# A change to a kernel

A Trainium2 kernel in raw Bass. Each change is traced through the code before it is run; then its result is given, and at the end why.

## The inputs

The reference program's inputs, by name, type and shape:

~~~text
L0_attn_x: float32 [4, 512, 128]
L0_attn_Wqa: float32 [128, 64]
L0_attn_Wqb: float32 [64, 128]
L0_attn_Wkva: float32 [128, 32]
L0_attn_Wkvb: float32 [32, 64]
L0_attn_Wout: float32 [128, 128]
L0_attn_bout: float32 [128]
L0_ffn_wi: float32 [512, 128]
L0_ffn_bi: float32 [512]
L0_ffn_wo: float32 [128, 512]
L0_ffn_bo: float32 [128]
L0_ffn_lora_A: float32 [8, 16, 128]
L0_ffn_lora_B: float32 [8, 512, 16]
L0_ffn_gate_w: float32 [8, 128]
L0_ffn_gate_b: float32 [8]
~~~

## The kernel

This version passes the check below. Parts that the changes do not touch are left out, as marked.

~~~python
from contextlib import ExitStack
import concourse.bass as bass
from concourse import mybir
ALU = mybir.AluOpType
ACT = mybir.ActivationFunctionType
AX = mybir.AxisListType
F32 = mybir.dt.float32
BF16 = mybir.dt.bfloat16
P = 128
LN_EPS = 1e-5
MASKED = -1e30
SLOTS = 8
MAX_ROW = 48
NPOS = 11
# ... lines 15 to 21 stand in the diff
HIDDEN_AT = [(2, 7), (2, 8), (3, 1), (3, 2)]
DOWN_AT = [(3, 3), (3, 4), (3, 5), (3, 6)]
SETUP_IDENT = 3
# ... lines 25 to 43 left out
def bass_preln_attention_moe_lora(nc: bass.Bass, x, w_q, w_kv, w_big, rows, tables, y):
    B, _, T, E = x.shape
    S = T * P
    D = 8
    H = E // D
    G = 4
    HG = H // G
    HK = H + G
    QL = w_q.shape[0]
    KVL = w_kv.shape[0]
    NE = 8
    R = P // NE
    FC = 4
    QKV = (HK + G) * D
    SCALE = float(D) ** -0.5
    assert S == 512 and E == P and HG == 4 and T == 4
    with ExitStack() as ctx:
        def sb(name, shape, dt=F32):
            return ctx.enter_context(nc.sbuf_tensor(name, shape, dt))
        def sem(name):
            return ctx.enter_context(nc.semaphore(name))
# ... lines 65 to 68 left out
        wi_t = wbig[:, o:o + FC * P].rearrange("p (c f) -> p c f", c=FC); o += FC * P
        lb_t = wbig[:, o:o + FC * P].rearrange("p (c f) -> p c f", c=FC); o += FC * P
        wo_t = wbig[:, o:o + FC * P].rearrange("p (c d) -> p c d", c=FC); o += FC * P
        la_gate_t = wbig[:, o:o + P + NE]; o += P + NE
        wout = wbig[:, o:o + P]; o += P
        bi = wbig[:, o:o + FC]; o += FC
# ... lines 75 to 80 left out
        wqkv = sb("wqkv", [P, QKV])
        neg_bi = sb("neg_bi", [P, FC])
        out_const = sb("out_const", [P, E])
        ident_f = sb("ident_f", [P, P])
# ... lines 85 to 92 left out
        xn1 = sb("xn1", [P, T, E])
        xn1_t = sb("xn1_t", [P, S])
# ... lines 95 to 103 left out
        q_t = sb("q_t", [P, G, 2, S], BF16)
        k_t = sb("k_t", [P, G, 2, S], BF16)
# ... lines 106 to 109 left out
        max_t = sb("max_t", [6, 2, S], BF16)
# ... lines 111 to 113 left out
        att = sb("att", [P, T, H, D])
        x_res = sb("x_res", [P, T, E])
        x_bias = sb("x_bias", [P, T, E])
        att_t = sb("att_t", [P, S])
        x1 = sb("x1", [P, T, E])
# ... lines 119 to 122 left out
        xn2 = sb("xn2", [P, T, E])
        xn2_t = sb("xn2_t", [P, S])
# ... lines 125 to 131 left out
        gate = sb("gate", [P, T])
# ... lines 133 to 138 left out
        u1 = sb("u1", [P, T, NE, R])
        ud = sb("ud", [P, T, NE, R])
        u1_t = sb("u1_t", [P, S])
# ... lines 142 to 149 stand in the diff
        pv_ps = ctx.enter_context(nc.psum_tensor("pv_ps", [P, S], F32))
# ... lines 151 to 156 stand in the diff
        small_in = sem("small_in")
        tab_in = sem("tab_in")
# ... lines 159 to 161 left out
        y_out = sem("y_out")
        setup = sem("setup")
        cleared = sem("cleared")
        wqkv_ps = sem("wqkv_ps")
# ... lines 166 to 171 stand in the diff
        x1_done = sem("x1_done")
        logit_read = sem("logit_read")
        u_copied = sem("u_copied")
# ... lines 175 to 177 left out
        exp_done = sem("exp_done")
        masked = sem("masked")
        pv_full = sem("pv_full")
        o_copied = sem("o_copied")
        att_done = sem("att_done")
        stats1 = sem("stats1")
        rstd1_done = sem("rstd1_done")
        xn1_done = sem("xn1_done")
        xn1t_done = sem("xn1t_done")
# ... lines 187 to 190 left out
        qt_done = sem("qt_done")
        kt_done = sem("kt_done")
# ... lines 193 to 196 left out
        att_t_done = sem("att_t_done")
        stats2 = sem("stats2")
        rstd2_done = sem("rstd2_done")
        xn2_done = sem("xn2_done")
        xn2t_done = sem("xn2t_done")
        logit_done = sem("logit_done")
        ex_done = sem("ex_done")
        hot_done = sem("hot_done")
        u_done = sem("u_done")
# ... lines 206 to 213 stand in the diff
        repeated = sem("repeated")
        c_prep = sem("c_prep")
        c_rotate = sem("c_rotate")
        c_max = sem("c_max")
        c_att = sem("c_att")
# ... lines 219 to 225 stand in the diff
            for g in range(G):
                if not (last and g >= 2):
                    jobs += [("q_t", g), ("k_t", g)]
                if g == 2 and not first:
                    jobs += [("u1_t", 0), ("ud_t", 0)]
                if g > 0 and not (last and g == 3):
                    jobs.append(("max_t", g))
                if not (first and g == 0):
                    jobs.append(("out_t", g))
# ... lines 235 to 265 stand in the diff
            return a_reader(before, 4 * b + at + {"q_t": 2, "k_t": 2, "out_t": -1, "max_t": 1}[before])
        def a_reader(name, group):
            return {"q_t": qt_done, "k_t": kt_done, "out_t": att_done, "max_t": maxt_done}[name], group + 1
        F_PREP = [["xn1_t", "qkv0", "qkv1"], []]
        F_FFN = [["xn2_t", "router0", "c0", "c0+", "c2", "c2+"],
                 ["att_t", "x1", "router1", "c1", "c1+", "c3", "c3+", "ffn"]]
        def f_bank(name):
            return 0 if name in F_PREP[0] + F_FFN[0] else 1
        def f_use(b, name):
# ... lines 275 to 284 stand in the diff
            if name in F_PREP[bank]:
# ... lines 286 to 295 stand in the diff
                return [(u_copied, b + 1)]
            if k > 0:
                return [f_reader(b, F_FFN[bank][k - 1])]
# ... lines 299 to 301 left out
        def f_reader(b, name):
            if name[0] == "c":
                if name[-1] == "+":
                    return hid_done, FC * (b + 1) + int(name[1]) + 1
# ... lines 306 to 312 stand in the diff
        def wait_apart(eng, semaphore, value):
            eng.wait_ge(semaphore, value)
            if not isinstance(value, int):
# ... lines 316 to 329 left out
        def _(sp):
            sp.dma_start(x_sb[:, :, :], x[0]).then_inc(x_in, 16)
            sp.dma_start(wq_in[:, :], w_q).then_inc(small_in, 16)
            sp.dma_start(wkv_in[:, :], w_kv).then_inc(small_in, 16)
# ... lines 334 to 342 left out
            def max_rows(n, g):
                sp.wait_ge(maxt_done, n + 1)
                for c in range(2):
                    r = 64 * c + MAX_ROW
                    sp.dma_start(q_t[r:r + 3, g, :, :], max_t[3 * c:3 * c + 3, :, :]).then_inc(max_rows_in, 16)
            def store(b):
                sp.wait_ge(y_done, b + 2)
                sp.dma_start(y[b], y_sb[:, :, :]).then_inc(y_out, 16)
            def step(b, first=False, last=False, load=True):
# ... lines 352 to 362 left out
            step(0, first=True)
            with sp.Fori(1, B - 2) as b:
# ... lines 365 to 372 stand in the diff
            for semaphore, count in HEAD_START:
                pool.sem_inc(semaphore, count)
# ... lines 375 to 381 left out
            done(nc.gpsimd.affine_select(out=ident_f[:, :], in_=ident_f[:, :], compare_op=ALU.not_equal, fill=1.0,
                                         base=0, pattern=[[-1, P]], channel_multiplier=1))
            assert n_setup == SETUP_IDENT
            def setup_others():
# ... lines 386 to 388 left out
                done(nc.gpsimd.affine_select(out=ident_b[:, :], in_=ident_b[:, :], compare_op=ALU.not_equal, fill=1.0,
                                             base=0, pattern=[[-1, P]], channel_multiplier=1))
                done(nc.gpsimd.affine_select(out=mask_b[:, :, :], in_=mask_b[:, :, :], compare_op=ALU.is_ge, fill=MASKED,
                                             base=0, pattern=[[0, HG], [-1, P]], channel_multiplier=1))
# ... lines 393 to 446 left out
            def step(b, first=False, last=False):
# ... lines 448 to 481 left out
        @block.scalar
        def _(act):
# ... lines 484 to 506 stand in the diff
                    wait_from(act, pv_full, n - 1)
                act.wait_ge(sc_full, EXP_UNITS * n + k + 1)
                nc.scalar.activation(probs[:, g % 2, k, :], sc_ps[:, k % 2, :], ACT.Exp, scale=SCALE)\
                  .then_inc(exp_done, 1)
            def o_copy(n):
                act.wait_ge(pv_full, n + 1)
                wait_from(act, att_done, n)
                nc.scalar.activation(o_sb[:, :], pv_ps[:, :], ACT.Copy).then_inc(o_copied, 1)
            def u_copy(b):
                act.wait_ge(logit_read, b + 1)
                nc.scalar.activation(u[:, :].rearrange("p (k t r) -> p k t r", k=2, t=2), router_ps[:, :, :, 0:P], ACT.Copy)\
                  .then_inc(u_copied, 1)
# ... lines 519 to 521 left out
            def repeat_mid_q(b):
                act.wait_ge(mid_done, 2 * b + 1)
                nc.scalar.activation(q_slots[:, :, 5, :], q_slots[:, :, 3, :], ACT.Copy).then_inc(repeated, 1)
            def repeat_k(b):
                act.wait_ge(parts_done, 2 * b + 2)
                nc.scalar.activation(k_slots[:, :, 1, 0:6, :], k_slots[:, :, 0, 0:6, :], ACT.Copy).then_inc(repeated, 1)
            def f_copy(b, name, out, ready):
                bank, k = f_use(b, name)
                act.wait_ge(f_full[bank], k + 1)
                nc.scalar.activation(out[:, :], f_ps[:, bank, :], ACT.Copy).then_inc(ready, 1)
            def a_copy(b, name, out):
                a_read(b + 1, name)
                nc.scalar.activation(out[:, :], a_ps[:, :], ACT.Copy).then_inc(ut_done, 1)
# ... lines 535 to 545 stand in the diff
                    f_copy(b, "xn2_t", xn2_t, xn2t_done)
                if (g, p) == (1, 6):
# ... lines 548 to 556 left out
            def step(b, first=False, last=False):
                for g in range(G):
                    n = 4 * b + g
                    for p in range(NPOS):
# ... lines 561 to 577 left out
                        if not first:
                            ffn_task(b - 1, g, p)
# ... lines 580 to 604 stand in the diff
                for t in range(T):
                    last = nc.vector.bn_stats(st[:, t, :], xs[:, t, :])
# ... lines 607 to 610 left out
                last.then_inc(ready, 1)
            def normalise(xs, mv, rs, out, tiles, ready):
# ... lines 613 to 615 left out
                if t == T - 1:
                    last.then_inc(ready, 1)
# ... lines 618 to 620 left out
            def normalise1(b, half):
                dve.wait_ge(rstd1_done, b + 1)
                wait_from(dve, xn1t_done, b)
# ... lines 624 to 639 left out
            def high_k(b):
                wait_from(dve, kt_done, 4 * b)
                nc.vector.tensor_copy(k_slots[:, :, 0, 2:5, :], rk[:, :, :].rearrange("p r (o d) -> p r o d", o=1)
                                      .to_broadcast([P, T * G, 3, D])).then_inc(high_done, 1)
# ... lines 644 to 651 left out
            def mid_k(b):
                dve.wait_ge(rest_done, 2 * b + 2)
                nc.vector.tensor_copy(k_slots[:, :, 0, 0:6:5, :], rest_k[:, :, :].rearrange("p r (o d) -> p r o d", o=1)
                                      .to_broadcast([P, T * G, 2, D])).then_inc(mid_done, 1)
# ... lines 656 to 659 left out
            def low_k(b):
                dve.wait_ge(mid_done, 2 * b + 2)
# ... lines 662 to 670 stand in the diff
                dve.wait_ge(max_full, MAX_UNITS * n + k + 1)
                if k == 0:
                    wait_from(dve, max_parts_done, n)
                src = max_ps[:, (g + k) % 2, 0:nh * width].rearrange("p (h k) -> p h k", h=nh)
                nc.vector.tensor_reduce(neg_max[:, t, h0:h0 + nh], src, AX.X, ALU.max, negate=True)\
                  .then_inc(max_done, 1)
# ... lines 677 to 688 left out
            def normalise_att(n, b, step, slot, g):
                dve.wait_ge(a_full, a_index(step, "out_t", slot) + 1)
                v = a_ps[:, :].rearrange("p (t h d) -> p t h d", t=T, h=HG)
                nc.vector.reciprocal(rcp[:, :, :], v[:, :, :, D]).then_inc(c_att, 1)
                dve.wait_ge(c_att, n + 1)
                if g == 0:
                    wait_from(dve, att_t_done, b)
                nc.vector.tensor_tensor(att[:, :, HG * g:HG * g + HG, :], v[:, :, :, 0:D],
                                        rcp[:, :, :].rearrange("p t (h o) -> p t h o", o=1)
                                        .to_broadcast([P, T, HG, D]), ALU.mult).then_inc(att_done, 1)
            def att_t_copy(b):
                bank, k = f_use(b, "att_t")
                dve.wait_ge(f_full[bank], k + 1)
                nc.vector.tensor_copy(att_t[:, :], f_ps[:, bank, :]).then_inc(att_t_done, 1)
            def residual(b):
                bank, k = f_use(b, "x1")
                dve.wait_ge(f_full[bank], k + 1)
                dve.wait_ge(bias_added, b + 1)
                dve.wait_ge(y_done, b + 1)
                nc.vector.tensor_tensor(x1[:, :, :], f_ps[:, bank, :].rearrange("p (t d) -> p t d", t=T),
                                        x_bias[:, :, :], ALU.add).then_inc(x1_done, 1)
            def stats2_of(b):
                dve.wait_ge(x1_done, b + 1)
                norm_stats(x1, st2, mv2, c_ffn, (ROUTER_CHAIN + 1) * b + 1, stats2)
            def normalise2(b, half):
                dve.wait_ge(rstd2_done, b + 1)
                normalise(x1, mv2, rstd2, xn2, range(2 * half, 2 * half + 2), xn2_done)
# ... lines 716 to 736 left out
            def router_best(b):
                dve.wait_ge(ex_done, b + 1)
                nc.vector.tensor_reduce(esum[:, :], ex[:, :, :], AX.X, ALU.add)
                for t in range(T):
                    last = nc.vector.max(out=best[:, t, :], in_=ex[:, t, :])
                link(last)
            def router_ties(b):
# ... lines 744 to 752 left out
            def router_first(b):
                linked(b, 4)
                link(nc.vector.tensor_reduce(tmax[:, :], tie1, AX.X, ALU.max))
                nc.vector.reciprocal(ersum[:, :], esum[:, :])
                linked(b, 5)
                link(nc.vector.tensor_tensor(hot1[:, :, :], tie1, over(tmax), ALU.is_equal))
            def router_others(b):
                linked(b, 6)
                link(nc.vector.scalar_tensor_tensor(out=tie2, in0=hot1[:, :, :], scalar=-2.0 * NE, in1=tie2,
                                                    op0=ALU.mult, op1=ALU.add))
                nc.vector.tensor_tensor(gate[:, :], tsum[:, :], ersum[:, :], ALU.mult)
                linked(b, 7)
                link(nc.vector.tensor_reduce(tmax[:, :], tie2, AX.X, ALU.max))
            def router_second(b):
                linked(b, 8)
                link(nc.vector.tensor_tensor(hot2[:, :, :], tie2, over(tmax), ALU.is_equal))
                linked(b, 9)
                nc.vector.tensor_tensor(hot_d[:, :, :], hot2[:, :, :], hot1[:, :, :], ALU.subtract).then_inc(hot_done, 1)
            def low_rank(b, expert):
                dve.wait_ge(u_copied, b + 1)
                if expert == 0:
                    linked(b, 6)
                else:
                    dve.wait_ge(hot_done, b + 1)
                out, hot = ((u1, hot1), (ud, hot_d))[expert]
# ... lines 778 to 800 stand in the diff
                    att_t_copy(b)
                if (g, p) == (0, 9):
# ... lines 803 to 809 left out
                if (g, p) in ROUTER_AT:
                    task, *args = ROUTER_AT[g, p]
# ... lines 812 to 820 stand in the diff
                    n = 4 * b + g
                    for p in range(NPOS):
# ... lines 823 to 850 left out
            nc.vector.memset(k_t[0:64, :, 1, :].bitcast(F32), 0.0).then_inc(cleared, 1)
            rotate_first(0)
            rotate_first(1)
            high_q(0)
            high_k(0)
# ... lines 856 to 862 stand in the diff
            nc.vector.scalar_tensor_tensor(out=out_const[:, :], in0=bo_row, scalar=2.0, in1=max_ps[:, 1, 0:E],
                                           op0=ALU.mult, op1=ALU.add).then_inc(const_done, 1)
# ... lines 865 to 871 stand in the diff
            step(0, first=True)
# ... lines 873 to 882 stand in the diff
                wait_from(pe, *a_previous(step, name, g))
            def f_write(b, name):
                for semaphore, value in f_previous(b, name):
# ... lines 886 to 917 stand in the diff
                    pe.wait_ge(qt_done, n + 1)
                    pe.wait_ge(kt_done, n + 1)
                wait_from(pe, max_done, MAX_UNITS * n + k - 1)
                bank = max_ps[:, (g + k) % 2, 0:nh * width].rearrange("p (h k) -> p h k", h=nh)
                for i in range(nh):
                    h = h0 + i
                    nc.tensor.matmul(bank[:, i, :], q_t[:, g, h // 2, t * P:(t + 1) * P], k_t[:, g, h % 2, 0:width],
                                     start=i == 0, stop=False, skip_group_check=True)
# ... lines 926 to 939 stand in the diff
                wait_from(pe, exp_done, EXP_UNITS * n + k - 1)
                for h, j, col in exp_place(k):
# ... lines 942 to 944 left out
            def weigh_values(n, b, g, k):
                j = (0, 1, 3, 2)[k]
                if k == 0:
                    wait_from(pe, o_copied, n)
                    pe.wait_ge(v_done, 2 * b + (2 if g == G - 1 else 1))
                pe.wait_ge(masked, 4 * n + k + 1)
                for h in range(HG):
                    unit, col = next((u, c) for u in range(EXP_UNITS) for hh, jj, c in exp_place(u) if (hh, jj) == (h, j))
                    last = nc.tensor.matmul(pv_ps[32 * h:32 * h + 32, j * P:S], v_aug[:, j, g, :],
                                            probs[:, g % 2, unit, col:col + S - j * P], start=k == 0, stop=k == 3,
                                            skip_group_check=True)
                if k == 3:
                    last.then_inc(pv_full, 1)
            def out_transpose(n, step, slot):
                a_write(step, "out_t", slot)
                pe.wait_ge(o_copied, n + 1)
                for t in range(T):
                    last = nc.tensor.transpose(a_ps[:, t * P:(t + 1) * P], o_sb[:, t * P:(t + 1) * P], ident_f[:, :])
                last.then_inc(a_full, 1)
            def f_transpose(b, name, src, ready, value):
                bank = f_write(b, name)
                pe.wait_ge(ready, value)
                for t in range(T):
                    last = nc.tensor.transpose(f_ps[:, bank, t * P:(t + 1) * P], src(t), ident_f[:, :])
                last.then_inc(f_full[bank], 1)
            def token_major(b, name, lhs, rhs, tiles, ready, value):
                bank = f_write(b, name)
                pe.wait_ge(ready, value)
                width = rhs.shape[1]
                for i, t in enumerate(tiles):
                    last = nc.tensor.matmul(f_ps[:, bank, i * width:(i + 1) * width], lhs[:, t * P:(t + 1) * P], rhs,
                                            start=True, stop=True)
                last.then_inc(f_full[bank], 1)
            def u_transpose(b, name, src, ready):
                a_write(b + 1, name)
                pe.wait_ge(u_done, ready)
                for t in range(T):
# ... lines 982 to 1000 stand in the diff
                    pe.wait_ge(hid_done, FC * (b + 2))
                bank, _ = f_use(b, "ffn")
                for c in range(FC):
                    last = nc.tensor.matmul(f_ps[:, bank, t * P:(t + 1) * P], hid[:, c, t * P:(t + 1) * P],
# ... lines 1005 to 1020 stand in the diff
                    u_transpose(b, "ud_t", ud, 2 * b + 2)
                for c in range(FC):
# ... lines 1023 to 1030 left out
            def step(b, first=False, last=False):
# ... lines 1032 to 1058 left out
                            ffn_task(b - 1, g, p)
            pe.wait_ge(small_in, 32)
            nc.tensor.matmul(max_ps[:, 0, 0:P], wq_in[:, 0:P], wq_in[:, P:2 * P], start=True, stop=True)
# ... lines 1062 to 1068 stand in the diff
            pe.wait_ge(big_in, 32)
            for c in range(FC):
                last = nc.tensor.matmul(max_ps[:, 1, 0:E], bi[:, c:c + 1].to_broadcast([P, P]), wo_t[:, c, :],
                                        start=c == 0, stop=c == FC - 1)
# ... lines 1073 to 1101 stand in the diff
    from concourse.bass_utils import run_bass_kernel_spmd
    w = {k: np.asarray(v) for k, v in inputs.items()}
    x = w["L0_attn_x"]
    B, S, E = x.shape
    T = S // P
    G, D = 4, 8
    H = E // D
    NE, R, _ = w["L0_ffn_lora_A"].shape
    F = w["L0_ffn_wi"].shape[0]
    FC = F // P
# ... lines 1112 to 1145 left out
~~~

## The check

Each version is built for the chip and then run in the instruction-level simulator with its race detector on. The run must end, and the outputs must be finite and agree with the reference within bounds. A version can fail by a data race, a semaphore race, a deadlock, NaN or inf, wrong values, a read of memory that it has not written, or a refusal by the build. The simulator fills memory that was never written with NaN and refuses most reads of bytes that still belong to an earlier tile.

## Change 1, to the kernel above

~~~diff
--- before.py
+++ after.py
@@ -15,7 +15,7 @@
 MAX_UNITS = 11
 EXP_UNITS = 10
 MAX_LEAD = 6
-BASE_AT = [(1, 8), (1, 7), (2, 9), (2, 10)]
+BASE_AT = [(1, 9), (1, 8), (2, 9), (2, 10)]
 FIRST_AT = [(2, 4), (2, 5), (2, 9), (2, 10)]
 RELU_AT = [(2, 5), (2, 6), (2, 10), (3, 0)]
 SECOND_AT = [(2, 6), (2, 7), (3, 0), (3, 1)]
@@ -142,8 +142,7 @@
         ud_t = sb("ud_t", [P, S])
         relu1 = sb("relu1", [P, FC, S])
         hid = sb("hid", [P, FC, S])
-        ffn = sb("ffn", [P, T, E])
-        gated = sb("gated", [P, T, E])
+        y_rest = sb("y_rest", [P, T, E])
         y_sb = sb("y_sb", [P, T, E])
         max_ps = ctx.enter_context(nc.psum_tensor("max_ps", [P, 2, S], F32))
         sc_ps = ctx.enter_context(nc.psum_tensor("sc_ps", [P, 2, S], F32))
@@ -151,6 +150,12 @@
         a_ps = ctx.enter_context(nc.psum_tensor("a_ps", [P, S], F32))
         f_ps = ctx.enter_context(nc.psum_tensor("f_ps", [P, 2, S], F32))
         a_bf = a_ps[:, :].bitcast(BF16)
+        first_xn1_t, first_qkv = sc_ps[:, 0, :], [sc_ps[:, 1, :], pv_ps[:, :]]
+        first_q_t = [a_bf, f_ps[:, 0, :].bitcast(BF16)]
+        first_k_t = [sc_ps[:, 0, :].bitcast(BF16), sc_ps[:, 1, :].bitcast(BF16)]
+        first_max_t = f_ps[:, 1, :].bitcast(BF16)
+        last_hidden = [max_ps[:, 0, :], max_ps[:, 1, :], sc_ps[:, 0, :], sc_ps[:, 1, :]]
+        last_down = [f_ps[:, 0, 0:P], f_ps[:, 1, 0:P], pv_ps[:, 0:P], a_ps[:, 0:P]]
         router_ps = f_ps[:, :, 0:2 * (P + NE)].rearrange("p k (t c) -> p k t c", t=2)
         q_slots = q_parts[:, :, :].rearrange("p r (s d) -> p r s d", d=D)
         k_slots = k_parts[:, :, :, :].rearrange("p r e (s d) -> p r e s d", d=D)
@@ -166,6 +171,7 @@
         wqkv_done = sem("wqkv_done")
         const_ps = sem("const_ps")
         const_done = sem("const_done")
+        first_full = sem("first_full")
         a_full = sem("a_full")
         f_full = [sem("f_full0"), sem("f_full1")]
         passed = sem("passed")
@@ -206,8 +212,10 @@
         ut_done = sem("ut_done")
         relu_done = sem("relu_done")
         hid_done = sem("hid_done")
-        ffn_done = sem("ffn_done")
+        rest_y_done = sem("rest_y_done")
         y_done = sem("y_done")
+        last_full = sem("last_full")
+        last_y = sem("last_y")
         high_done = sem("high_done")
         rest_done = sem("rest_done")
         mid_done = sem("mid_done")
@@ -219,7 +227,7 @@
         c_ffn = sem("c_ffn")
         c_pool = sem("c_pool")
         c_pool2 = sem("c_pool2")
-        HEAD_START = [(stats2, 1), (hid_done, FC), (ffn_done, 1), (y_done, 1), (y_out, 16)]
+        HEAD_START = [(stats2, 1), (hid_done, FC), (y_done, 1), (y_out, 16)]
         block = ctx.enter_context(nc.Block())
         def a_jobs(first, last):
             jobs = []
@@ -235,31 +243,24 @@
                 if g == 0:
                     jobs.append(("max_t", g))
             return jobs
-        PRO_JOBS = [("q_t", 0), ("k_t", 0), ("q_t", 1), ("k_t", 1), ("max_t", 0)]
+        LAST_STORES = [(0, T - 1), (T - 1, T)]
         LAST_JOBS = [("out_t", 0), ("u1_t", 0), ("ud_t", 0)]
         def a_index(b, name, g=0):
-            if isinstance(b, int) and b < 0:
-                return PRO_JOBS.index((name, g))
             if isinstance(b, int) and b == B:
                 return a_index(B - 1, "out_t", 3) + 1 + LAST_JOBS.index((name, g))
             first, last = isinstance(b, int) and b == 0, isinstance(b, int) and b == B - 1
             k = a_jobs(first, last).index((name, g))
             if first:
-                return len(PRO_JOBS) + k
-            return (b - 1) * len(a_jobs(False, False)) + (len(PRO_JOBS) + len(a_jobs(True, False)) + k)
+                return k
+            return (b - 1) * len(a_jobs(False, False)) + (len(a_jobs(True, False)) + k)
         def a_previous(b, name, g=0):
-            if isinstance(b, int) and b < 0:
-                k = PRO_JOBS.index((name, g))
-                if k == 0:
-                    return qt_done, 0
-                return a_reader(*PRO_JOBS[k - 1])
             if isinstance(b, int) and b == B:
                 k = LAST_JOBS.index((name, g))
                 return [a_reader("out_t", 4 * B - 2), a_reader("out_t", 4 * B - 1), (ut_done, 2 * B - 1)][k]
             jobs = a_jobs(isinstance(b, int) and b == 0, isinstance(b, int) and b == B - 1)
             k = jobs.index((name, g))
             if k == 0:
-                return a_reader("out_t", 4 * b - 2) if not isinstance(b, int) or b else a_reader("max_t", 0)
+                return (a_reader("out_t", 4 * b - 2) if not isinstance(b, int) or b else (qt_done, 0))
             before, at = jobs[k - 1]
             if before in ("u1_t", "ud_t"):
                 return ut_done, 2 * b - 1 if before == "u1_t" else 2 * b
@@ -275,10 +276,10 @@
             bank = f_bank(name)
             if name in F_PREP[bank]:
                 ffns = 0 if isinstance(b, int) and b < 2 else b - 2
-                preps, k = b, F_PREP[bank].index(name)
+                preps, k = b - 1, F_PREP[bank].index(name)
             else:
                 ffns, k = b, F_FFN[bank].index(name)
-                preps = min(b + 3, B) if isinstance(b, int) else b + 3
+                preps = min(b + 3, B) - 1 if isinstance(b, int) else b + 2
             return bank, len(F_FFN[bank]) * ffns + (len(F_PREP[bank]) * preps + k)
         def f_previous(b, name):
             bank = f_bank(name)
@@ -286,10 +287,8 @@
                 k = F_PREP[bank].index(name)
                 if k > 0:
                     return [f_reader(b, F_PREP[bank][k - 1])]
-                if isinstance(b, int) and b == 0:
+                if isinstance(b, int) and b == 1:
                     return []
-                if isinstance(b, int) and b == 1:
-                    return [f_reader(0, F_PREP[bank][-1])]
                 return [f_reader(b - 1, F_PREP[bank][-1]), f_reader(b - 3, F_FFN[bank][-1])]
             k = F_FFN[bank].index(name)
             if k > 0 and F_FFN[bank][k - 1][0] == "r":
@@ -306,7 +305,7 @@
                 return relu_done, FC * b + int(name[1]) + 1
             return {"xn1_t": (xn1t_done, b + 1), "qkv0": (raw_done, 2 * b + 1), "qkv1": (raw_done, 2 * b + 2),
                     "att_t": (att_t_done, b + 1), "x1": (x1_done, b + 1), "xn2_t": (xn2t_done, b + 1),
-                    "ffn": (ffn_done, b + 2)}[name]
+                    "ffn": (y_done, b + 2)}[name]
         def wait_from(eng, semaphore, value):
             if not (isinstance(value, int) and value <= 0):
                 eng.wait_ge(semaphore, value)
@@ -365,8 +364,10 @@
                 step(b)
             step(B - 2, load=False)
             step(B - 1, last=True, load=False)
-            store(B - 1)
-            sp.wait_ge(y_out, 16 * (B + 1))
+            for t0, t1 in LAST_STORES:
+                sp.wait_ge(last_y, t1)
+                sp.dma_start(y[B - 1][:, t0:t1, :], y_sb[:, t0:t1, :]).then_inc(y_out, 16)
+            sp.wait_ge(y_out, 16 * (B + len(LAST_STORES)))
         @block.gpsimd
         def _(pool):
             n_setup = 0
@@ -484,23 +485,38 @@
             def a_read(b, name, g=0):
                 act.wait_ge(a_full, a_index(b, name, g) + 1)
             def raw_copy(b, j):
-                bank, k = f_use(b, f"qkv{j}")
-                act.wait_ge(f_full[bank], k + 1)
+                if isinstance(b, int) and b == 0:
+                    act.wait_ge(first_full, 2 + j)
+                    src = first_qkv[j]
+                else:
+                    bank, k = f_use(b, f"qkv{j}")
+                    act.wait_ge(f_full[bank], k + 1)
+                    src = f_ps[:, bank, :]
                 if j == 0:
                     wait_from(act, rope_done, b)
                     wait_from(act, v_done, 2 * b)
                 nc.scalar.activation(raw[:, 2 * j:2 * j + 2, :],
-                                     f_ps[:, bank, 0:2 * QKV].rearrange("p (t c) -> p t c", t=2), ACT.Copy)\
+                                     src[:, 0:2 * QKV].rearrange("p (t c) -> p t c", t=2), ACT.Copy)\
                   .then_inc(raw_done, 1)
             def k_t_copy(n, step, slot, g):
-                a_read(step, "k_t", slot)
+                if slot is None:
+                    act.wait_ge(first_full, (5, 7)[n])
+                    src = first_k_t[n]
+                else:
+                    a_read(step, "k_t", slot)
+                    src = a_bf
                 wait_from(act, sc_full, EXP_UNITS * (n - 3))
-                nc.scalar.activation(k_t[0:64, g, 0, :], a_bf[0:64, 0:S], ACT.Copy)
-                nc.scalar.activation(k_t[64:P, g, 1, :], a_bf[64:P, 0:S], ACT.Copy).then_inc(kt_done, 1)
+                nc.scalar.activation(k_t[0:64, g, 0, :], src[0:64, 0:S], ACT.Copy)
+                nc.scalar.activation(k_t[64:P, g, 1, :], src[64:P, 0:S], ACT.Copy).then_inc(kt_done, 1)
             def max_t_copy(n, step, slot):
-                a_read(step, "max_t", slot)
+                if slot is None:
+                    act.wait_ge(first_full, 8)
+                    src = first_max_t
+                else:
+                    a_read(step, "max_t", slot)
+                    src = a_bf
                 wait_from(act, max_rows_in, 32 * n)
-                nc.scalar.activation(max_t[:, :, :], a_bf[0:6, :].rearrange("p (a q) -> p a q", a=2), ACT.Copy)\
+                nc.scalar.activation(max_t[:, :, :], src[0:6, :].rearrange("p (a q) -> p a q", a=2), ACT.Copy)\
                   .then_inc(maxt_done, 1)
             def exp_unit(n, g, k):
                 if k == 0:
@@ -535,11 +551,16 @@
             def router_exp(b):
                 act.wait_ge(logit_done, b + 1)
                 nc.scalar.activation(ex[:, :, :], logit[:, :, :], ACT.Exp).then_inc(ex_done, 1)
-            def relu(b, c):
-                bank, k = f_use(b, f"c{c}")
-                act.wait_ge(f_full[bank], k + 1)
+            def relu(b, c, last=False):
+                if last:
+                    act.wait_ge(last_full, c + 1)
+                    src = last_hidden[c]
+                else:
+                    bank, k = f_use(b, f"c{c}")
+                    act.wait_ge(f_full[bank], k + 1)
+                    src = f_ps[:, bank, :]
                 act.wait_ge(hid_done, FC * (b + 1))
-                nc.scalar.activation(relu1[:, c, :], f_ps[:, bank, :], ACT.Relu, bias=bi[:, c:c + 1])\
+                nc.scalar.activation(relu1[:, c, :], src, ACT.Relu, bias=bi[:, c:c + 1])\
                   .then_inc(relu_done, 1)
             def ffn_task(b, g, p):
                 if (g, p) == (1, 3):
@@ -580,25 +601,32 @@
             REPEAT_AT = {(1, 5): repeat_high_q, (1, 8): repeat_mid_q, (1, 10): repeat_k}
             act.wait_ge(wqkv_ps, 1)
             nc.scalar.activation(wqkv[:, :], max_ps[:, 0, 0:QKV], ACT.Copy).then_inc(wqkv_done, 1)
-            f_copy(0, "xn1_t", xn1_t, xn1t_done)
+            act.wait_ge(first_full, 1)
+            nc.scalar.activation(xn1_t[:, :], first_xn1_t, ACT.Copy).then_inc(xn1t_done, 1)
             raw_copy(0, 0)
             raw_copy(0, 1)
             repeat_high_q(0)
             repeat_mid_q(0)
             repeat_k(0)
             act.wait_ge(cleared, 1)
-            k_t_copy(0, -1, 0, 0)
-            k_t_copy(1, -1, 1, 1)
-            max_t_copy(0, -1, 0)
+            k_t_copy(0, -1, None, 0)
+            k_t_copy(1, -1, None, 1)
+            max_t_copy(0, -1, None)
             act.wait_ge(big_in, 32)
             step(0, first=True)
             with act.Fori(1, B - 1) as b:
                 step(b)
             step(B - 1, last=True)
             o_copy(4 * B - 1)
-            for g in range(G):
-                for p in range(NPOS):
-                    ffn_task(B - 1, g, p)
+            f_copy(B - 1, "xn2_t", xn2_t, xn2t_done)
+            router_exp(B - 1)
+            u_copy(B - 1)
+            a_copy(B - 1, "u1_t", u1_t)
+            relu(B - 1, 0, last=True)
+            relu(B - 1, 1, last=True)
+            a_copy(B - 1, "ud_t", ud_t)
+            relu(B - 1, 2, last=True)
+            relu(B - 1, 3, last=True)
         @block.vector
         def _(dve):
             def norm_stats(xs, st, mv, chain, k, ready):
@@ -662,9 +690,14 @@
                 nc.vector.tensor_tensor(k_slots[:, :, 0, 1, :], rest_k[:, :, :], k_slots[:, :, 0, 0, :], ALU.subtract)\
                   .then_inc(parts_done, 1)
             def q_t_copy(n, step, slot, g):
-                dve.wait_ge(a_full, a_index(step, "q_t", slot) + 1)
+                if slot is None:
+                    dve.wait_ge(first_full, (4, 6)[n])
+                    src = first_q_t[n]
+                else:
+                    dve.wait_ge(a_full, a_index(step, "q_t", slot) + 1)
+                    src = a_bf[:, :]
                 wait_from(dve, sc_full, EXP_UNITS * (n - 3))
-                nc.vector.tensor_copy(q_t[:, g, :, :].rearrange("p a q -> p (a q)"), a_bf[:, :])\
+                nc.vector.tensor_copy(q_t[:, g, :, :].rearrange("p a q -> p (a q)"), src)\
                   .then_inc(qt_done, 1)
             def max_unit(n, g, k):
                 t, h0, nh, width = max_place(k)
@@ -778,23 +811,33 @@
                 nc.vector.tensor_tensor(out[:, :, :, :], u[:, :].rearrange("p (t e r) -> p t e r", t=T, e=NE),
                                         hot[:, :, :].rearrange("p t (e o) -> p t e o", o=1)
                                         .to_broadcast([P, T, NE, R]), ALU.mult).then_inc(u_done, 1)
-            def hidden(b, c):
-                bank, k = f_use(b, f"c{c}+")
-                dve.wait_ge(f_full[bank], k + 1)
-                nc.vector.scalar_tensor_tensor(out=hid[:, c, :], in0=f_ps[:, bank, :], scalar=neg_bi[:, c:c + 1],
+            def hidden(b, c, last=False):
+                if last:
+                    dve.wait_ge(last_full, FC + c + 1)
+                    src = last_hidden[c]
+                else:
+                    bank, k = f_use(b, f"c{c}+")
+                    dve.wait_ge(f_full[bank], k + 1)
+                    src = f_ps[:, bank, :]
+                nc.vector.scalar_tensor_tensor(out=hid[:, c, :], in0=src, scalar=neg_bi[:, c:c + 1],
                                                in1=relu1[:, c, :], op0=ALU.max, op1=ALU.add).then_inc(hid_done, 1)
-            def add_out_const(b):
+            def output_rest(b):
+                dve.wait_ge(hot_done, b + 1)
+                for t in range(T):
+                    last = nc.vector.scalar_tensor_tensor(out=y_rest[:, t, :], in0=out_const[:, :], scalar=gate[:, t:t + 1],
+                                                          in1=x1[:, t, :], op0=ALU.mult, op1=ALU.add)
+                last.then_inc(rest_y_done, 1)
+            def output_tile(b, t, src):
+                return nc.vector.scalar_tensor_tensor(out=y_sb[:, t, :], in0=src,
+                                                      scalar=gate[:, t:t + 1], in1=y_rest[:, t, :],
+                                                      op0=ALU.mult, op1=ALU.add)
+            def output(b):
                 bank, k = f_use(b, "ffn")
                 dve.wait_ge(f_full[bank], k + 1)
-                nc.vector.tensor_tensor(ffn[:, :, :], f_ps[:, bank, :].rearrange("p (t d) -> p t d", t=T),
-                                        out_const[:, :].rearrange("p (o d) -> p o d", o=1).to_broadcast([P, T, E]),
-                                        ALU.add).then_inc(ffn_done, 1)
-            def output(b):
-                dve.wait_ge(ffn_done, b + 2)
+                dve.wait_ge(rest_y_done, b + 1)
                 dve.wait_ge(y_out, 16 * (b + 1))
                 for t in range(T):
-                    last = nc.vector.scalar_tensor_tensor(out=y_sb[:, t, :], in0=ffn[:, t, :], scalar=gate[:, t:t + 1],
-                                                          in1=x1[:, t, :], op0=ALU.mult, op1=ALU.add)
+                    last = output_tile(b, t, f_ps[:, bank, t * P:(t + 1) * P])
                 last.then_inc(y_done, 1)
             def ffn_task(b, g, p):
                 if (g, p) == (0, 7):
@@ -812,9 +855,9 @@
                     task(b, *args)
                 if (g, p) in HIDDEN_AT:
                     hidden(b, HIDDEN_AT.index((g, p)))
+                if (g, p) == (2, 3):
+                    output_rest(b)
                 if (g, p) == (3, 8):
-                    add_out_const(b)
-                if (g, p) == (3, 9):
                     output(b)
             def step(b, first=False, last=False):
                 for g in range(G):
@@ -856,7 +899,7 @@
             rests_first()
             for task in (mid_q, mid_k, low_q, low_k):
                 task(0)
-            q_t_copy(0, -1, 0, 0)
+            q_t_copy(0, -1, None, 0)
             dve.wait_ge(big_in, 32)
             nc.vector.tensor_scalar(neg_bi[:, :], bi, -1.0, None, ALU.mult)
             dve.wait_ge(const_ps, 1)
@@ -865,7 +908,7 @@
             for k in range(MAX_UNITS):
                 max_unit(0, 0, k)
                 if k == 1:
-                    q_t_copy(1, -1, 1, 1)
+                    q_t_copy(1, -1, None, 1)
             split_max(0)
             for k in range(MAX_LEAD):
                 max_unit(1, 1, k)
@@ -873,10 +916,29 @@
             with dve.Fori(1, B - 1) as b:
                 step(b)
             step(B - 1, last=True)
-            normalise_att(4 * B - 1, B - 1, B, 0, 3)
-            for g in range(G):
-                for p in range(NPOS):
-                    ffn_task(B - 1, g, p)
+            b = B - 1
+            normalise_att(4 * b + 3, b, B, 0, 3)
+            att_t_copy(b)
+            residual(b)
+            stats2_of(b)
+            normalise2(b, 0)
+            normalise2(b, 1)
+            router_logits(b)
+            router_best(b)
+            router_ties(b)
+            router_first(b)
+            low_rank(b, 0)
+            router_others(b)
+            router_second(b)
+            low_rank(b, 1)
+            output_rest(b)
+            for c in range(FC):
+                hidden(b, c, last=True)
+            dve.wait_ge(rest_y_done, b + 1)
+            dve.wait_ge(y_out, 16 * (b + 1))
+            for t in range(T):
+                dve.wait_ge(last_full, 2 * FC + t + 1)
+                output_tile(b, t, last_down[t]).then_inc(last_y, 1)
         @block.tensor
         def _(pe):
             def a_write(step, name, g=0):
@@ -886,32 +948,44 @@
                     pe.wait_ge(semaphore, value)
                 return f_bank(name)
             def project(b, j):
-                bank = f_write(b, f"qkv{j}")
+                if isinstance(b, int) and b == 0:
+                    out, ready = first_qkv[j], first_full
+                else:
+                    bank = f_write(b, f"qkv{j}")
+                    out, ready = f_ps[:, bank, :], f_full[bank]
                 pe.wait_ge(xn1t_done, b + 1)
                 for i in range(2):
                     t = 2 * j + i
-                    last = nc.tensor.matmul(f_ps[:, bank, i * QKV:(i + 1) * QKV], xn1_t[:, t * P:(t + 1) * P], wqkv[:, :],
+                    last = nc.tensor.matmul(out[:, i * QKV:(i + 1) * QKV], xn1_t[:, t * P:(t + 1) * P], wqkv[:, :],
                                             start=True, stop=True)
-                last.then_inc(f_full[bank], 1)
+                last.then_inc(ready, 1)
             def xn1_transpose(b):
                 f_transpose(b, "xn1_t", lambda t: xn1[:, t, :], xn1_done, b + 1)
             def q_transpose(b, step, slot, g):
-                a_write(step, "q_t", slot)
+                if slot is None:
+                    out, ready = first_q_t[g], first_full
+                else:
+                    a_write(step, "q_t", slot)
+                    out, ready = a_bf, a_full
                 pe.wait_ge(parts_done, 2 * b + 1)
                 pe.wait_ge(repeated, 2 * b + 1)
                 for pp in range(2):
                     for t in range(T):
                         h = t * H + HG * g + 2 * pp
-                        last = nc.tensor.transpose(a_bf[:, pp * S + t * P:pp * S + (t + 1) * P],
+                        last = nc.tensor.transpose(out[:, pp * S + t * P:pp * S + (t + 1) * P],
                                                    q_parts[:, h:h + 2, :].rearrange("p h r -> p (h r)"), ident_b[:, :])
-                last.then_inc(a_full, 1)
+                last.then_inc(ready, 1)
             def k_transpose(b, step, slot, g):
-                a_write(step, "k_t", slot)
+                if slot is None:
+                    out, ready = first_k_t[g], first_full
+                else:
+                    a_write(step, "k_t", slot)
+                    out, ready = a_bf, a_full
                 pe.wait_ge(repeated, 2 * b + 2)
                 for t in range(T):
-                    last = nc.tensor.transpose(a_bf[:, t * P:(t + 1) * P],
+                    last = nc.tensor.transpose(out[:, t * P:(t + 1) * P],
                                                k_parts[:, t * G + g, :, :].rearrange("p e r -> p (e r)"), ident_b[:, :])
-                last.then_inc(a_full, 1)
+                last.then_inc(ready, 1)
             def max_unit(n, g, k):
                 t, h0, nh, width = max_place(k)
                 if k == 0:
@@ -926,14 +1000,18 @@
                 nc.tensor.matmul(bank[:, :, width - P:width], ident_b[:, :], mask_b[:, 0:nh, :],
                                  start=False, stop=True, skip_group_check=True).then_inc(max_full, 1)
             def max_transpose(n, step, slot):
-                a_write(step, "max_t", slot)
+                if slot is None:
+                    out, ready = first_max_t, first_full
+                else:
+                    a_write(step, "max_t", slot)
+                    out, ready = a_bf, a_full
                 pe.wait_ge(max_parts_done, n + 1)
                 for pp in range(2):
                     for t in range(T):
-                        last = nc.tensor.transpose(a_bf[0:6, pp * S + t * P:pp * S + (t + 1) * P],
+                        last = nc.tensor.transpose(out[0:6, pp * S + t * P:pp * S + (t + 1) * P],
                                                    max_parts[:, t, 2 * pp:2 * pp + 2, :].rearrange("p h c -> p (h c)"),
                                                    ident_b[:, :])
-                last.then_inc(a_full, 1)
+                last.then_inc(ready, 1)
             def exp_unit(n, g, k):
                 if k == 0:
                     pe.wait_ge(max_rows_in, 32 * (n + 1))
@@ -982,19 +1060,25 @@
                     last = nc.tensor.transpose(a_ps[:, t * P:(t + 1) * P],
                                                src[:, t, :, :].rearrange("p e r -> p (e r)"), ident_f[:, :])
                 last.then_inc(a_full, 1)
-            def base(b, c):
-                bank = f_write(b, f"c{c}")
-                nc.tensor.matmul(f_ps[:, bank, :], wi_t[:, c, :], xn2_t[:, :], start=True, stop=False, skip_group_check=True)
-            def first_expert(b, c):
+            def base(b, c, last=False):
+                out = last_hidden[c] if last else f_ps[:, f_write(b, f"c{c}"), :]
+                nc.tensor.matmul(out, wi_t[:, c, :], xn2_t[:, :], start=True, stop=False, skip_group_check=True)
+            def first_expert(b, c, last=False):
                 bank = f_bank(f"c{c}")
+                out, ready = (last_hidden[c], last_full) if last else (f_ps[:, bank, :], f_full[bank])
                 pe.wait_ge(ut_done, 2 * b + 1)
-                nc.tensor.matmul(f_ps[:, bank, :], lb_t[:, c, :], u1_t[:, :], start=False, stop=False,
-                                 skip_group_check=True).then_inc(f_full[bank], 1)
-            def second_expert(b, c):
-                bank = f_write(b, f"c{c}+")
+                nc.tensor.matmul(out, lb_t[:, c, :], u1_t[:, :], start=False, stop=False, skip_group_check=True)\
+                  .then_inc(ready, 1)
+            def second_expert(b, c, last=False):
+                if last:
+                    pe.wait_ge(relu_done, FC * b + c + 1)
+                    out, ready = last_hidden[c], last_full
+                else:
+                    bank = f_write(b, f"c{c}+")
+                    out, ready = f_ps[:, bank, :], f_full[bank]
                 pe.wait_ge(ut_done, 2 * b + 2)
-                nc.tensor.matmul(f_ps[:, bank, :], lb_t[:, c, :], ud_t[:, :], start=False, stop=True,
-                                 skip_group_check=True).then_inc(f_full[bank], 1)
+                nc.tensor.matmul(out, lb_t[:, c, :], ud_t[:, :], start=False, stop=True, skip_group_check=True)\
+                  .then_inc(ready, 1)
             def down(b, t):
                 if t == 0:
                     f_write(b, "ffn")
@@ -1005,16 +1089,22 @@
                                             wo_t[:, c, :], start=c == 0, stop=c == FC - 1)
                 if t == T - 1:
                     last.then_inc(f_full[bank], 1)
+            def att_transpose(b):
+                f_transpose(b, "att_t", lambda t: att[:, t, :, :].rearrange("p h d -> p (h d)"), att_done, 4 * (b + 1))
+            def xn2_transpose(b):
+                f_transpose(b, "xn2_t", lambda t: xn2[:, t, :], xn2_done, b + 1)
+            def router_products(b):
+                token_major(b, "router0", xn2_t, la_gate_t, range(0, 2), xn2t_done, b + 1)
+                token_major(b, "router1", xn2_t, la_gate_t, range(2, T), xn2t_done, b + 1)
             def ffn_task(b, g, p):
                 if (g, p) == (0, 6):
-                    f_transpose(b, "att_t", lambda t: att[:, t, :, :].rearrange("p h d -> p (h d)"), att_done, 4 * (b + 1))
+                    att_transpose(b)
                 if (g, p) == (0, 8):
                     token_major(b, "x1", att_t, wout, range(T), att_t_done, b + 1)
                 if (g, p) == (1, 3):
-                    f_transpose(b, "xn2_t", lambda t: xn2[:, t, :], xn2_done, b + 1)
+                    xn2_transpose(b)
                 if (g, p) == (1, 4):
-                    token_major(b, "router0", xn2_t, la_gate_t, range(0, 2), xn2t_done, b + 1)
-                    token_major(b, "router1", xn2_t, la_gate_t, range(2, T), xn2t_done, b + 1)
+                    router_products(b)
                 if (g, p) == (2, 2):
                     u_transpose(b, "u1_t", u1, 2 * b + 1)
                 if (g, p) == (2, 4):
@@ -1062,7 +1152,10 @@
             nc.tensor.matmul(max_ps[:, 0, P:QKV], wkv_in[:, 0:P], wkv_in[:, P:P + QKV - P], start=True, stop=True)\
               .then_inc(wqkv_ps, 1)
             pe.wait_ge(setup, SETUP_IDENT)
-            xn1_transpose(0)
+            pe.wait_ge(xn1_done, 1)
+            for t in range(T):
+                last = nc.tensor.transpose(first_xn1_t[:, t * P:(t + 1) * P], xn1[:, t, :], ident_f[:, :])
+            last.then_inc(first_full, 1)
             pe.wait_ge(wqkv_done, 1)
             project(0, 0)
             project(0, 1)
@@ -1073,29 +1166,53 @@
             last.then_inc(const_ps, 1)
             pe.wait_ge(setup, SETUP)
             pe.wait_ge(cleared, 1)
-            q_transpose(0, -1, 0, 0)
-            k_transpose(0, -1, 0, 0)
+            q_transpose(0, -1, None, 0)
+            k_transpose(0, -1, None, 0)
             for k in range(MAX_UNITS):
                 if k == 1:
                     pe.wait_ge(const_done, 1)
                 max_unit(0, 0, k)
                 if k == 1:
-                    q_transpose(0, -1, 1, 1)
-                if k == 4:
-                    k_transpose(0, -1, 1, 1)
-            max_transpose(0, -1, 0)
-            for k in range(MAX_LEAD):
+                    q_transpose(0, -1, None, 1)
+                    k_transpose(0, -1, None, 1)
+            max_unit(1, 1, 0)
+            max_transpose(0, -1, None)
+            for k in range(1, MAX_LEAD):
                 max_unit(1, 1, k)
             step(0, first=True)
             with pe.Fori(1, B - 1) as b:
                 step(b)
             step(B - 1, last=True)
+            b = B - 1
             for k in range(T):
-                weigh_values(4 * B - 1, B - 1, G - 1, k)
-            out_transpose(4 * B - 1, B, 0)
-            for g in range(G):
-                for p in range(NPOS):
-                    ffn_task(B - 1, g, p)
+                weigh_values(4 * b + 3, b, G - 1, k)
+            out_transpose(4 * b + 3, B, 0)
+            att_transpose(b)
+            token_major(b, "x1", att_t, wout, range(T), att_t_done, b + 1)
+            xn2_transpose(b)
+            router_products(b)
+            pe.wait_ge(hid_done, FC * (b + 1))
+            pe.wait_ge(exp_done, 4 * B * EXP_UNITS)
+            for c in range(FC):
+                base(b, c, last=True)
+            u_transpose(b, "u1_t", u1, 2 * b + 1)
+            first_expert(b, 0, last=True)
+            first_expert(b, 1, last=True)
+            u_transpose(b, "ud_t", ud, 2 * b + 2)
+            first_expert(b, 2, last=True)
+            first_expert(b, 3, last=True)
+            for c in range(FC):
+                second_expert(b, c, last=True)
+            pe.wait_ge(u_copied, b + 1)
+            pe.wait_ge(o_copied, 4 * B)
+            pe.wait_ge(ut_done, 2 * B)
+            for c in range(FC):
+                pe.wait_ge(hid_done, FC * (b + 1) + c + 1)
+                for t in range(T):
+                    product = nc.tensor.matmul(last_down[t], hid[:, c, t * P:(t + 1) * P], wo_t[:, c, :],
+                                               start=c == 0, stop=c == FC - 1, skip_group_check=True)
+                    if c == FC - 1:
+                        product.then_inc(last_full, 1)
 def kernel(**inputs):
     import numpy as np
     import concourse.bacc as bacc
~~~

### Trace

1. The hunks, in order:
- `BASE_AT` moves c0 and c1 one slot later.
- `ffn` and `gated` go, and `y_rest` comes in.
- PSUM aliases appear over `sc_ps`, `pv_ps`, `a_ps`, `f_ps` and `max_ps`. New semaphores are `first_full`, `rest_y_done`, `last_full` and `last_y`. `ffn_done` goes, from `HEAD_START` as well.
- `PRO_JOBS` leaves the `a_full` numbering, and prep 0 leaves the `f_full` numbering.
- The "ffn" reader becomes `y_done`.
- The last store is split in two.
- `raw_copy`, `k_t_copy`, `max_t_copy`, `q_t_copy` and the PE producers gain first-batch sources. `relu`, `hidden`, `base` and the experts gain last-batch ones.
- The output is split into `output_rest` and `output`.
- The prologue moves k transpose 1 and the first unit of group 1. ACT, DVE and PE get straight-line tails.

2. `first_full` counts. PE increments in this order: xn1 (1), qkv0 (2), qkv1 (3), q0 (4), k0 (5), q1 (6), k1 (7), max (8). The readers wait 1, `2 + j` = 2 and 3, `(4, 6)[n]`, `(5, 7)[n]` and 8. All match. All increments come from PE, whose matmuls complete in program order by the Trainium skill's TensorE page.

3. Prologue banks. xn1 goes to sc bank 0, and ACT reads it before `xn1t_done` 1. `project(0, 0)` waits for that, so k0 may overwrite sc bank 0. qkv0 goes to sc bank 1 and qkv1 to pv. k1 overwrites sc bank 1 after `repeated` 2, which ACT raises on data derived from `raw` and after its own raw copies. q0 uses `a_ps`, q1 f bank 0, and max f bank 1, none of them in use earlier. A 2S bf16 row is 2048 bytes, exactly one bank. `src[0:6, :]` holds 1024 elements, which splits into 2 by 512. Each transpose writes runs of 128 bf16, even and word-aligned, so the paired-word rule of the PSUM page is respected.

4. Are those banks free when step 0 reuses them? `a_previous` for batch 0 gives `(qt_done, 0)`, which `wait_from` drops. The reader of `a_ps` was q copy 0, and `pe.wait_ge(qt_done, n + 1)` in `max_unit(0, 0, 0)` covers it. `f_previous(1, "xn1_t")` gives `[]`. The reader of f bank 0 was q copy 1, and `max_unit(1, 1, 0)` waits `qt_done` 2 and `kt_done` 2 before step 0. That also frees both sc banks. f bank 1 is read before `maxt_done` 1, which precedes `max_rows_in` 32, for which `exp_unit` waits. The pv read is upstream of all the q and k parts.

5. Moved `max_unit(1, 1, 0)`. Its bank is (1+0)%2 = 1 and its wait is `max_done` 11+0-1 = 10. Unit 9 of group 0 was the last user of bank 1, so it has been read. Unit 10 sits in bank 0. Can it deadlock? It needs `qt_done` 2, which DVE gives after its unit 1, and `kt_done` 2, which ACT gives after `first_full` 7. PE raised 7 at k == 1. DVE reaches `split_max(0)` without needing group 1, so `max_transpose` then proceeds. The following unit 1 waits `max_done` 11, also supplied. The constant in max bank 1 is still protected by `const_done` at k == 1.

6. Numbering. For prep 1, `preps` = 0 and `ffns` = 0, so its first wait is f_full 1. For ffn 0, `preps` is 2 with int b, or b + 2 in the loop, which counts preps 1 and 2. For ffn B-1, min(B+2, B)-1 = B-1 preps. The counts agree. For `a_full`, step 0 starts at k. A middle step starts at len(first) + (b-1)·len(mid), and the last step and `LAST_JOBS` continue from there.
The `q_t`, `k_t` and `max_t` reader counts still include the prologue's increments, because those copies still raise the same semaphores. No shift is owed there.

7. `BASE_AT`. c0 at (1,9) still waits `u_copied` through `f_write`. A later slot brings it closer to neither expert: `FIRST_AT` starts at (2,4). Prep positions in bank 0 are left out, but `f_use` places prep ahead of the whole ffn sequence.

8. The output split. (ffn + const)·gate + x1 equals ffn·gate + (const·gate + x1), so the value is kept. `output_tile` has one PSUM tensor and one SBUF tensor, a legal pair. `output_rest(b)` waits `hot_done` b+1, after the gate write on the same queue, and x1 was waited for in `stats2_of`. Does it overwrite `y_rest` too early? `output(b-1)` raises `y_done` to b+1, and `residual(b)` waits for that earlier on DVE. The same wait protects x1 and gate. Could DVE stand at (2,3) before its own `router_second`? `ROUTER_AT` is left out. PE asks for `ud_t` by the slots before `SECOND_AT` (2,6), and router tasks come ahead of `output_rest` within a slot. The printed lines show no lateness, but cannot exclude it.

9. y counts. `y_done` is 1 from the head start, then b+2 after `output(b)`, as `store` and the "ffn" reader expect. The tail raises `last_y` instead, and nothing printed waits for `y_done` B+1. SP waits `last_y` 3 and 4, storing tiles 0 to 2 and then 3. `y_out` ends at 16 + 16(B-1) + 32 = 16(B+2), which is the wait. DVE's `y_out` ≥ 16B is reached by the store of B-2.

10. Tail hidden layer. `exp_done` ≥ 4·B·EXP_UNITS frees sc. The max banks were read before the last exponentials could start, through `max_parts_done`, `maxt_done` and `max_rows_in`. `xn2_t` was waited for in `router_products`. `last_full` goes 1 to 4 for the first experts, 5 to 8 for the second and 9 to 12 for down. The readers wait c+1, FC+c+1 and 2FC+t+1. The second expert waits `relu_done` FC·b+c+1, so ACT has left that bank.
PE and ACT orders interleave: u1, relu 0, relu 1, then ud. The ud transpose waits `ut_done` 2B-1, given by ACT's first `a_copy`. ACT's relu 0 and 1 need from PE only `last_full` 1 and 2, issued before ud. There is no cycle.

11. Tail down. Its four groups use four different banks, so the bank-wide clearing of `first_mm` in the PSUM page disturbs none. f banks 0 and 1 are freed by `u_copied`, which itself followed `logit_read`. pv is freed by `o_copied` 4B, and `a_ps` by `ut_done` 2B. `hid_done` FC(b+1)+c+1 matches each `hidden`. DVE reads tile t's bank while PE writes a later tile in another bank, so there is no collision.

12. DVE tail order. The attention copy, residual, stats, both normalise halves, logits, best, ties, first, low rank 0, others, second and low rank 1 follow. The chain values 4 to 9 appear in that order, and `low_rank(b, 0)` needs 6, linked in `router_first`. Pool's own tail is left out and supplies rstd2 as before.

13. Weighing. No fault was found. The riskiest new access is prep 1 overwriting f bank 0 behind an empty wait list, closed by `pe.wait_ge(qt_done, n + 1)` in `max_unit(1, 1, 0)`. The unseen router slots leave a small risk of a hang at (2,3). The forecast is that the version passes.

Verdict before the run: it passes the check (chance of passing: 85 in 100).

### Result

The version passed the check.

## Why change 1 passed

A near version failed with a data race:

~~~text
PsumBankConflict: PSUM bank conflict (core 0): DVE READ(f_ps) and the earlier PE WRITE(f_ps) both use PSUM bank 7, partitions 0-31, and nothing orders them: the earlier instruction is PE instruction #1574 and engine DVE is only synchronized with PE instructions through #1571.
Prior Instruction I-4211 :  PE Matmult out=[dt.float32@f_ps_set+896:[[1024, 128], [1, 128]]] in=[dt.float32@wbig_set+1408:[[1804, 128], [1, 128]], dt.float32@hid_set+1920:[[2048, 128], [1, 128]]] start_tensor_calc=False stop_tensor_calc=True tile_size=(128, 128) tile_position=(0, 0)  update:S[last_full]++1
[cut]
~~~

From that version to this one (the hunks that bear on the fault; 2 others are left out):

~~~diff
--- before.py
+++ after.py
@@ -156,4 +156,5 @@
         first_max_t = f_ps[:, 1, :].bitcast(BF16)
         last_hidden = [max_ps[:, 0, :], max_ps[:, 1, :], sc_ps[:, 0, :], sc_ps[:, 1, :]]
+        last_down = [f_ps[:, 0, 0:P], f_ps[:, 1, 0:P], pv_ps[:, 0:P], a_ps[:, 0:P]]
         router_ps = f_ps[:, :, 0:2 * (P + NE)].rearrange("p k (t c) -> p k t c", t=2)
         q_slots = q_parts[:, :, :].rearrange("p r (s d) -> p r s d", d=D)
@@ -938,5 +939,5 @@
             for t in range(T):
                 dve.wait_ge(last_full, 2 * FC + t + 1)
-                output_tile(b, t, f_ps[:, 1, :]).then_inc(last_y, 1)
+                output_tile(b, t, last_down[t]).then_inc(last_y, 1)
         @block.tensor
         def _(pe):
@@ -1204,9 +1205,11 @@
                 second_expert(b, c, last=True)
             pe.wait_ge(u_copied, b + 1)
+            pe.wait_ge(o_copied, 4 * B)
+            pe.wait_ge(ut_done, 2 * B)
             for c in range(FC):
                 pe.wait_ge(hid_done, FC * (b + 1) + c + 1)
                 for t in range(T):
-                    product = nc.tensor.matmul(f_ps[:, 1, t * P:(t + 1) * P], hid[:, c, t * P:(t + 1) * P], wo_t[:, c, :],
-                                               start=c == 0 and t == 0, stop=c == FC - 1, skip_group_check=True)
+                    product = nc.tensor.matmul(last_down[t], hid[:, c, t * P:(t + 1) * P], wo_t[:, c, :],
+                                               start=c == 0, stop=c == FC - 1, skip_group_check=True)
                     if c == FC - 1:
                         product.then_inc(last_full, 1)
~~~

The tail's down projection is the easiest place to break. `product.then_inc(last_full, 1)` fires after each of the four tiles of the last `c`, and DVE waits only for `2 * FC + t + 1` before `output_tile`. DVE therefore reads tile t while PE may still be writing tiles t+1 to 3.

In the near version all four tiles lay in `f_ps[:, 1, ...]`. The message names a DVE read and the PE write `f_ps_set+896`. 896 is 512 + 384, so it is t = 3 of bank 1 of `f_ps`, PSUM bank 7. DVE was synchronized through #1571, and the write is #1574, three later. Likely the reader is tile 0, whose wait is 9.

The PSUM page states the rule: two engines may not touch one bank and quadrant together, whatever the columns. The message applies the same rule.

`last_down` gives each tile its own bank (two in `f_ps`, one each in `pv_ps` and `a_ps`), so the same per-tile wait suffices. The borrowed banks are free: `pe.wait_ge(o_copied, 4 * B)` follows the last read of `pv_ps`, `pe.wait_ge(ut_done, 2 * B)` the last of `a_ps`, and `u_copied` the router reads of `f_ps`. Separate banks also make `start=c == 0` per tile safe, since its clearing covers a whole bank.

On a chip. No chip run of this version is shown, and a pass in the simulator leaves that open.

The trace in hindsight. The forecast was right. Step 11 decided it: "Its four groups use four different banks", with the later-tile write put in another bank and each bank's release named. Step 7 is false in "brings it closer to neither expert": c0 moves from (1, 8) to (1, 9), nearer to `FIRST_AT`'s (2, 4), though still ahead of it. Step 13 ranks prep 1's empty wait list as riskiest, while the near run failed in the tail of step 11. Step 8 leaned on the left-out `ROUTER_AT`, though PE's slot for `ud_t`, (2, 4), is printed; step 12 took Pool's tail as unchanged. The pass settles the doubt about a hang at (2, 3) for the simulator.

To carry over. When a change lets one engine read tiles one by one while TensorE still writes later tiles, check that no tile it may still be writing shares a PSUM bank and quadrant with the tile being read; disjoint columns of one bank do not suffice. For each borrowed bank, find the wait that follows its last reader.
